# A change to a kernel

A Trainium2 kernel in raw Bass. Each change is traced through the code before it is run; then its result is given, and at the end why.

## The inputs

From the reference program:

~~~python
kernel_name = 'mk_xattn_ffn_d1_seqx_r8_9e6e47'
~~~

The reference program's inputs, by name, type and shape:

~~~text
x: float32 [16, 128, 256]
fside_S2_0: float32 [128]
ctx_2048: float32 [16, 128, 256]
L0_xattn_k: float32 [16, 256]
L0_ffn_Wg: float32 [16, 256]
L0_ffn_W1: float32 [16, 176, 256]
L0_ffn_W3: float32 [16, 176, 256]
L0_ffn_W2: float32 [16, 256, 176]
L0_ffn_Ws1: float32 [352, 256]
L0_ffn_Ws3: float32 [352, 256]
L0_ffn_Ws2: float32 [256, 352]
~~~

## The kernel

This version passes the check below. Parts that the changes do not touch are left out, as marked.

~~~python
from contextlib import ExitStack
import numpy as np
import concourse.bass as bass
from concourse import mybir
ALU = mybir.AluOpType
ACT = mybir.ActivationFunctionType
AX_X = mybir.AxisListType.X
F32 = mybir.dt.float32
BF16 = mybir.dt.bfloat16
I32 = mybir.dt.int32
U32 = mybir.dt.uint32
P = 128
B, D, L = 16, 128, 256
H, C = 16, 8
HH = H // 2
UNITS = B * D // P
LB = L // P
KV = HH * P
EPS = 1e-5
E, TOPK, G = 16, 4, 4
GE = E // G
TOP_G = 2
INTER = 176
HI = INTER // 2
# ... lines 25 to 31 stand in the diff
GT = 4
GROUPS = UNITS // GT
TB = GT
BATCHES = UNITS // TB
ROUTE0 = 6
# ... lines 37 to 43 stand in the diff
ROUND = float(3 << 22)
def build(nc, x_d, ctx_d, ctxt_d, ctxr_d, toep_d, bias_d, wg_d, w13_d, w2_d, ws13_d, ws2_d, out_d):
    rows_d = nc.dram_tensor("rows_scratch", ((E + 1) * REGION, ROW), F32, kind="Internal").ap()
    y_d = nc.dram_tensor("y_scratch", (TOPK * TOK + 2 * E * P, L), F32, kind="Internal").ap()
    with ExitStack() as ctx:
        def sb(name, shape, dt=F32):
            return ctx.enter_context(nc.sbuf_tensor(name, shape, dt))
        def sem(name):
            return ctx.enter_context(nc.semaphore(name))
        heads_ps = [ctx.enter_context(nc.psum_tensor(f"heads{i}", [P, 1024], F32)) for i in range(2)]
        bank = [heads_ps[i // 2][:, i % 2 * 512:(i % 2 + 1) * 512] for i in range(4)]
        bank += [ctx.enter_context(nc.psum_tensor(f"bank{i}", [P, 512], F32)) for i in range(4, 8)]
        w13 = sb("w13", [P, E, LB, 2 * INTER])
        ws13 = sb("ws13", [P, LB, 2, SW])
        ws2 = sb("ws2", [P, len(CHUNKS), L])
        w2 = sb("w2", [HI, E, 2, L])
# ... lines 60 to 70 left out
        resid = sb("resid", [P, UNITS, L])
        rows = sb("rows", [P, UNITS, ROW])
        xn_tr_all = sb("xn_tr_all", [P, UNITS, LB, P])
# ... lines 74 to 78 left out
        ident = sb("ident", [P, P])
# ... lines 80 to 83 left out
        before = sb("before", [P, P], BF16)
        ones = sb("ones", [P, P], BF16)
        low = sb("low", [P, G, G])
        io_e = sb("io_e", [P, E])
# ... lines 88 to 93 stand in the diff
        top_i = sb("top_i", [P, TB, 8], U32)
        sel_bf = sb("sel_bf", [P, UNITS, E], BF16)
# ... lines 96 to 101 stand in the diff
        wide_rep = ctx_rep[:].rearrange("p q h l -> p (q h l)")
        NE = TB * E
        SMALL = 160
        tmp = sb("route_tmp", [P, 13 * NE + SMALL])
# ... lines 106 to 111 stand in the diff
            cut[0] += n
            return tf[:, cut[0] - n:cut[0]]
        xg = [carve(ROW) for _ in range(DEPTH)]
        x_tr = [carve(L).rearrange("p (b n) -> p b n", b=LB) for _ in range(2)]
        act1 = [carve(INTER) for _ in range(2)]
        hid = [carve(INTER) for _ in range(2)]
        hid_tr = [carve(2 * P)[0:HI, :].rearrange("p (b n) -> p b n", b=2) for _ in range(2)]
        y_sb = [carve(L) for _ in range(DEPTH)]
        picked = carve(2 * DEPTH).rearrange("p (b i) -> p b i", i=2)
        act_s = [kv_flat[:, 3 * GT * P:4 * GT * P], prod[:, 0, 0:2, :].rearrange("p h l -> p (h l)")]
        hid_s = [mem.rearrange("p (c n) -> p c n", c=len(CHUNKS))
# ... lines 123 to 137 stand in the diff
        up_ps = [bank[i][:, 0:2 * INTER] for i in (0, 1)]
        ht_ps = [bank[i][0:HI, 0:2 * P].rearrange("p (b n) -> p b n", b=2) for i in (2, 3)]
        dn_ps = [bank[i][:, 0:L] for i in (4, 5)]
        xt_ps = [bank[i][:, 0:L].rearrange("p (b n) -> p b n", b=LB) for i in (6, 7)]
        wait_taken = sem("wait_taken")
        toep_in = [sem(f"toep_in{n}") for n in range(4)]
        bias_in, wg_in, wsh_in, w_in = sem("bias_in"), sem("wg_in"), sem("wsh_in"), sem("w_in")
        x_in = [sem(f"x_in{n}") for n in range(5)]
        ctr_in, cn_in, cr_in = ([sem(f"{n}{q}") for q in range(2)] for n in ("ctx_tr_in", "ctx_n_in", "ctx_rep_in"))
        const = sem("const")
        skipw_ready, sums_ready = sem("skipw_ready"), sem("sums_ready")
        m1, q1, e1, p1, b1 = sem("mean1"), sem("square1"), sem("vareps1"), sem("rstd1"), sem("shift1")
# ... lines 150 to 153 left out
        m2, q2, e2, p2, b2 = sem("mean2"), sem("square2"), sem("vareps2"), sem("rstd2"), sem("shift2")
        row_ready, xt_done, xnt_all = sem("row_ready"), sem("xt_done"), sem("xnt_all")
        logits_done, logits_ready = sem("logits_done"), sem("logits_ready")
        r = sem("route_step")
        counted, pad_ready, owners_ready, map_done = sem("counted"), sem("pad_ready"), sem("owners_ready"), sem("map_done")
        mx_sub, exp_done, sel_ready, rank_done, slots_ready, map_ready, placed = (
            sem("mx_sub"), sem("exp_done"), sem("sel_ready"), sem("rank_done"), sem("slots_ready"), sem("map_ready"), sem("placed"))
        scattered, padded = sem("scattered"), sem("padded")
        s_up, s_silu, s_hid, s_down = sem("shared_up"), sem("shared_silu"), sem("shared_hid"), sem("shared_down")
        rows_in = [sem(f"rows_in{b}") for b in range(DEPTH)]
        xtr_ps, xtr_ready, up_done, silu_done, hid_ready, ht_done, htr_ready, dn_done = (
            sem("xtr_ps"), sem("xtr_ready"), sem("up_done"), sem("silu_done"), sem("hid_ready"), sem("ht_done"),
# ... lines 166 to 172 stand in the diff
        def v_forward(q):
            part = v[:, q, :]
            return bass.AP(part.tensor, part.offset + P - 1, [list(part.ap[0]), [P, LB], [-1, P]])
        def at_least(eng, s, n):
            if isinstance(n, int) and n <= 0:
                return
# ... lines 179 to 193 stand in the diff
                sp.dma_start(resid[:, lo:hi, :], x_d[lo:hi].rearrange("u p l -> p u l")).then_inc(landed, 16)
            def load_tr(u):
                if u >= 2:
                    sp.wait_ge(kv_ready, u - 1)
                sp.dma_start(ctx_tr[:, u % 2, :, :].rearrange("p b n -> p (b n)"), ctxt_d[u]).then_inc(ctr_in[u % 2], 16)
            def load_n(u):
                if u >= 2:
                    sp.wait_ge(skip_ready, u - 1)
                    sp.wait_ge(vc_ready, u - 1)
                sp.dma_start(ctx_n[:, u % 2, :], ctx_d[u]).then_inc(cn_in[u % 2], 16)
# ... lines 204 to 242 left out
            sp.dma_start(rows_d[E * REGION:E * REGION + P], pad_row[:, 1, :]).then_inc(padded, 16)
            for e in range(E):
                at = sp.value_load(pad_at[0:1, e:e + 1], min_val=0, max_val=E * REGION)
                sp.dma_start(rows_d[bass.ds(at, P)], pad_row[:, 0, :]).then_inc(padded, 16)
            sp.wait_ge(map_ready, 1)
            sp.wait_ge(padded, 16 * (E + 1))
            def gather(t, b, before):
                if not (isinstance(t, int) and t < DEPTH):
                    sp.wait_ge(xtr_ps, t - (DEPTH - 1))
                    sp.wait_ge(taken, t - (DEPTH - 1))
                at = sp.value_load(tile_row[0:1, bass.ds(t, 1)], min_val=0, max_val=E * REGION)
# ... lines 254 to 264 stand in the diff
                for b in range(DEPTH):
                    sp.wait_ge(y_sent[b], sends[b])
                sp.dma_start(into.rearrange("p k u l -> p u (k l)"), y_v[:, bass.ds(u0, units), :]).then_inc(signal, 16)
            def store(i, u0, units):
                sp.wait_ge(finished, i + 1)
                sp.dma_start(out_d[bass.ds(u0, units)].rearrange("u p l -> p u l"), resid[:, bass.ds(u0, units), :]
                             ).then_inc(out_sent, 16)
            def gathers(m, lo, hi):
                for j in range(lo, hi):
                    gather(m * 8 + j, j % DEPTH, m * 2 + j // DEPTH)
# ... lines 275 to 304 stand in the diff
        @block.scalar
        def _(act):
            def moments(x, ln, u, m, sq, e):
# ... lines 308 to 409 left out
            def routed_step(t, b, before):
                p = b % 2
                silu(t, p)
                if not (isinstance(t, int) and t == LIVE - 1):
# ... lines 414 to 420 stand in the diff
        def _(pool):
            n = [0]
            def done(ins):
                n[0] += 1
                ins.then_inc(const, 1)
                pool.wait_ge(const, n[0])
# ... lines 427 to 457 left out
            def scatter(u, choices):
# ... lines 459 to 461 left out
                for k in choices:
                    pool.indirect_dma_start(
                        rows_d, bass.IndirectOffsetOnAxis(ap=slot_i[:, u, k:k + 1].bitcast(U32), axis=0),
                        rows[:, u, :], None).then_inc(scattered, 16)
            def routing_constants():
# ... lines 467 to 469 left out
                done(nc.gpsimd.memset(low[:], 1.0))
                done(nc.gpsimd.affine_select(out=low[:], in_=low[:], compare_op=ALU.is_gt, fill=0.0, base=0,
                                             pattern=[[1, G], [-1, G]], channel_multiplier=0))
                exact = dict(allow_small_or_imprecise_dtypes=True)
# ... lines 474 to 479 stand in the diff
                done(nc.gpsimd.memset(pad_row[:, :, 0:L + E], 0.0))
                done(nc.gpsimd.iota(pad_row[:, :, L + E:], [[E * P, 2], [P, E]], base=TOPK * TOK, channel_multiplier=1,
                                    **exact))
# ... lines 483 to 503 left out
            for u in range(UNITS - ROUTE0 - TB, UNITS):
                if u >= PACED:
                    pool.wait_ge(scattered, 16 * TOPK * u)
                scatter(u, range(TOPK))
            def send(t, b):
                pool.wait_ge(y_ready, t + 1)
                pool.wait_ge(dest_ready, t + 1)
                part(pool)
                pool.indirect_dma_start(
                    y_d, bass.IndirectOffsetOnAxis(ap=dest_i[b][:, 0:1].bitcast(U32), axis=0),
                    y_sb[b], None).then_inc(y_sent[b], 16)
# ... lines 515 to 522 stand in the diff
                dve.wait_ge(ctr_in[u % 2], 16 * (u // 2 + 1))
                dve.wait_ge(vt_ps, u + 1)
                if u >= 2:
                    dve.wait_ge(conv_done, 2 * (u - 1))
                nc.vector.tensor_tensor(
# ... lines 528 to 530 left out
                    .to_broadcast([P, LB * 2 * HH, C, C]), ALU.mult).then_inc(kv_ready, 1)
            def kv_half(par):
# ... lines 533 to 535 left out
                for blk in range(LB):
                    for m in range(2):
                        last = nc.vector.tensor_tensor(
# ... lines 539 to 573 left out
            def then(ins):
                n[0] += 1
                ins.then_inc(r, 1)
                dve.wait_ge(r, n[0])
# ... lines 578 to 603 left out
            def groups(b):
# ... lines 605 to 608 left out
                own = gm.unsqueeze(3).to_broadcast([P, TB, G, G])
# ... lines 610 to 623 left out
            def choose(b):
                for t in range(TB):
                    last = nc.vector.max(top8[:, t, :], te(5)[:, t, :])
                then(last)
                for t in range(TB):
                    last = nc.vector.max_index(top_i[:, t, :], top8[:, t, :], te(5)[:, t, :])
# ... lines 630 to 639 left out
            def places(b):
# ... lines 641 to 646 left out
                nc.vector.scalar_tensor_tensor(out[:, :, L + E:], te(8), 1.0,
                                               io_tok[:, tiles_of(b)].unsqueeze(2).to_broadcast([P, TB, E]),
                                               ALU.mult, ALU.add).then_inc(placed, 1)
# ... lines 650 to 653 left out
            def slots(b):
                wv = wide.rearrange("p (t k e) -> p t k e", k=TOPK, e=E)
                then(nc.vector.tensor_tensor(wv, onehot, te(2).unsqueeze(2).to_broadcast([P, TB, TOPK, E]),
                                             ALU.mult))
                slot_f = small(144, TB * TOPK)
                then(nc.vector.tensor_reduce(slot_f, wide.rearrange("p (n e) -> p n e", e=E), AX_X, ALU.add))
# ... lines 660 to 670 stand in the diff
                dve.wait_ge(counted, 1)
                then(nc.vector.tensor_copy(cnt, count_ps.rearrange("p t e -> p e t")))
                for at in range(0, E, TB):
                    last = nc.vector.tensor_tensor_scan(upto[:, at:at + TB, :].rearrange("p e u -> p (e u)"), go_on[:],
# ... lines 675 to 677 left out
                nc.vector.tensor_tensor(pad_at[:], upto[0:1, :, UNITS - 1], io_reg[0:1, :], ALU.add).then_inc(pad_ready, 1)
            def tile_starts():
                then(nc.vector.tensor_scalar(full, upto, 1.0 / P, ROUND, ALU.mult, ALU.add))
                then(nc.vector.tensor_scalar(full, full, ROUND, float(P), ALU.subtract, ALU.mult))
                then(nc.vector.tensor_tensor(short, full, upto, ALU.is_lt))
# ... lines 683 to 717 stand in the diff
                then(nc.vector.tensor_scalar(after, after, float(DEPTH), None, ALU.add))
                then(nc.vector.tensor_scalar(left, after, 1.0 / DEPTH, ROUND, ALU.mult, ALU.add))
                then(nc.vector.tensor_scalar(left, left, ROUND, float(DEPTH), ALU.subtract, ALU.mult))
                then(nc.vector.tensor_tensor(after, left, after, ALU.is_gt))
                then(nc.vector.scalar_tensor_tensor(left, after, -1.0 * DEPTH, left, ALU.mult, ALU.add))
                then(nc.vector.tensor_scalar(tile_row[:, TILES:].rearrange("p (i b) -> p i b", b=DEPTH), left, 16.0 / DEPTH, None,
# ... lines 724 to 730 stand in the diff
                b, stage = (u - ROUTE0) // TB, (u - ROUTE0) % TB
                if b >= 0 and stage == 0:
                    if b >= 1:
# ... lines 734 to 769 left out
            def hidden_shared(s):
                g, c = divmod(s, len(CHUNKS))
                rows_c = CHUNKS[c][1]
                dve.wait_ge(s_silu, s + 1)
                if g >= 2:
                    dve.wait_ge(s_down, GT * (g - 1))
                nc.vector.tensor_tensor(hid_s[g % 2][0:rows_c, c, :], act_s[s % 2][0:rows_c, :],
                                        bank[2 * (s % 2) + 1][0:rows_c, :], ALU.mult).then_inc(s_hid, 1)
            def add_z(u):
                dve.wait_ge(s_down, u + 1)
                nc.vector.tensor_tensor(resid[:, u, :], dn_ps[u % 2], resid[:, u, :], ALU.add).then_inc(z_added, 1)
            def take(t, b, before):
                src = xg[b]
                dve.wait_ge(rows_in[b], before * 16 + 16)
# ... lines 784 to 792 stand in the diff
            add_x(UNITS - 1)
            hidden_shared(0)
            keep_groups(2)
# ... lines 796 to 824 left out
            add_z(5)
            tile_starts()
            hidden_shared(7)
# ... lines 828 to 838 stand in the diff
            hidden_shared(10)
            hidden_shared(11)
            add_z(10)
# ... lines 842 to 844 left out
            def routed_step(t, b, before):
# ... lines 846 to 852 left out
            def add_part(i, to, mem, step):
                if step == 0:
                    nc.vector.tensor_tensor(mem[:, 0], mem[:, 0], mem[:, 1], ALU.add).then_inc(added, 1)
                if step == 1:
                    nc.vector.tensor_tensor(mem[:, 2], mem[:, 2], mem[:, 3], ALU.add).then_inc(added, 1)
                if step == 2:
                    dve.wait_ge(added, i * 3 + 2)
                    nc.vector.tensor_tensor(mem[:, 0], mem[:, 0], mem[:, 2], ALU.add).then_inc(added, 1)
                if step == 3:
                    dve.wait_ge(added, i * 3 + 3)
                    nc.vector.tensor_tensor(to, to, mem[:, 0], ALU.add).then_inc(finished, 1)
            def add_pair(i, u0, step):
# ... lines 865 to 892 stand in the diff
                pe.wait_ge(v_ready, u + 1)
                if u >= 1:
                    pe.wait_ge(kv_ready, u)
                for blk in range(LB):
                    last = nc.tensor.transpose(tr_ps[:, blk, :], v[:, u % 2, blk * P:(blk + 1) * P], ident[:])
                last.then_inc(vt_ps, 1)
            def convolve(u, par):
# ... lines 900 to 912 left out
                for i in range(HH // 2):
# ... lines 914 to 916 left out
                    last = nc.tensor.matmul(y_ps[par][:, i, P:], kv[:, q, 1, h * P:(h + 1) * P],
                                            toep[:, q * HH + h, 0:P], start=False, stop=True)
                last.then_inc(conv_done, 1)
            def sums(u, par):
# ... lines 921 to 925 left out
                for c in range(4):
                    last = nc.tensor.matmul(bank[4][32 * c:32 * c + 32, 0:L], sum_i[:, par, :],
# ... lines 928 to 936 left out
            def transpose_xn(u):
# ... lines 938 to 941 left out
                for blk in range(LB):
                    last = nc.tensor.transpose(xn_ps[:, blk, :], rows[:, u, blk * P:(blk + 1) * P], ident[:])
                last.then_inc(xt_done, 1)
            def router(u):
# ... lines 946 to 948 left out
                for blk in range(LB):
                    last = nc.tensor.matmul(logit_ps, xn_tr_all[:, u, blk, :], wg[:, blk, :],
                                            start=blk == 0, stop=blk == LB - 1)
                last.then_inc(logits_done, 1)
            def ranks(b):
# ... lines 954 to 960 left out
                for t in range(hi - 1):
                    to = max(t + 1, lo)
                    last = nc.tensor.matmul(rank_ps[b][:, to - lo:, :], ones[:],
# ... lines 964 to 988 left out
            def up(t, p, b):
                pe.reg_load(expert_of[b], tile_e[0:1, bass.ds(t, 1)])
                e = pe.snap(expert_of[b], min_val=0, max_val=E - 1)
# ... lines 992 to 997 stand in the diff
                                            start=blk == 0, stop=blk == LB - 1)
                last.then_inc(up_done, 1)
            def turn_h(w, p):
# ... lines 1001 to 1003 left out
                for c in range(2):
                    last = nc.tensor.transpose(ht_ps[p][:, c, :], hid[p][:, c * HI:(c + 1) * HI], ident[:])
                last.then_inc(ht_done, 1)
# ... lines 1007 to 1012 stand in the diff
                    last = nc.tensor.transpose(xt_ps[p][:, blk, :], src[:, blk * P:(blk + 1) * P], ident[:])
                last.then_inc(xtr_ps, 1)
            def tile_lists():
# ... lines 1016 to 1023 stand in the diff
                c0, rows_c = CHUNKS[c]
                if s >= 2:
                    pe.wait_ge(s_hid, s - 1)
                pe.wait_ge(xnt_all, GT * (g + 1))
                for w in range(2):
                    for blk in range(LB):
                        last = nc.tensor.matmul(
# ... lines 1031 to 1033 left out
                last.then_inc(s_up, 1)
            def down_shared(u):
                g, i = divmod(u, GT)
                pe.wait_ge(s_hid, len(CHUNKS) * (g + 1))
                if u >= 2:
                    pe.wait_ge(z_added, u - 1)
                for c, (_, rows_c) in enumerate(CHUNKS):
                    last = nc.tensor.matmul(dn_ps[u % 2], hid_s[g % 2][0:rows_c, c, i * P:(i + 1) * P],
                                            ws2[0:rows_c, c, :], start=c == 0, stop=c == len(CHUNKS) - 1)
                last.then_inc(s_down, 1)
            def down(t, p, b):
                e = pe.snap(expert_of[b], min_val=0, max_val=E - 1)
# ... lines 1046 to 1051 stand in the diff
                                            start=c == 0, stop=c == 1)
                last.then_inc(dn_done, 1)
            sums(UNITS - 1, 0)
# ... lines 1055 to 1088 left out
            def routed_step(t, b, before):
# ... lines 1090 to 1095 left out
                else:
                    if isinstance(t, int) and t < 4:
                        pe.wait_ge(z_added, UNITS - 3 + t)
# ... lines 1099 to 1105 stand in the diff
def kernel(x, fside_S2_0, ctx_2048, L0_xattn_k, L0_ffn_Wg, L0_ffn_W1, L0_ffn_W3, L0_ffn_W2, L0_ffn_Ws1, L0_ffn_Ws3,
           L0_ffn_Ws2):
    import concourse.bacc as bacc
# ... lines 1109 to 1132 left out
    ins = [nc.dram_tensor(n, a.shape, mybir.dt.from_np(a.dtype), kind="ExternalInput").ap() for n, a in arrays.items()]
# ... lines 1134 to 1138 left out
~~~

## The check

Each version is built for the chip and then run in the instruction-level simulator with its race detector on. The run must end, and the outputs must be finite and agree with the reference within bounds. A version can fail by a data race, a semaphore race, a deadlock, NaN or inf, wrong values, a read of memory that it has not written, or a refusal by the build. The simulator fills memory that was never written with NaN and refuses most reads of bytes that still belong to an earlier tile.

## Change 1, to the kernel above

~~~diff
--- before.py
+++ after.py
@@ -25,7 +25,9 @@
 NSH = 2
 TOK = B * D
 REGION = TOK + P
-TILES = TOK * TOPK // P + E
+TILES = TOK * TOPK // P + E // 2
+MIXED0, MIXED = 16, E // 2
+HALF = P // 2
 ROW = L + 2 * E
 SW = NSH * INTER
 CHUNKS = tuple((c, min(P, SW - c)) for c in range(0, SW, P))
@@ -37,7 +39,7 @@
 WARM_UP = 22
 WARM_ON = 10
 DEPTH = 4
-LIVE = TILES - 1
+LIVE = TILES
 PAIRS = UNITS // 2 - 1
 SPANS = tuple((2 * i, 2) for i in range(PAIRS)) + ((UNITS - 2, 1), (UNITS - 1, 1))
 PACED = 8
@@ -88,6 +90,7 @@
         go_on = sb("go_on", [P, TB * E])
         io_tok = sb("io_tok", [P, UNITS])
         io_p = sb("io_p", [P, 1])
+        io_2e = sb("io_2e", [P, MIXED])
         io_reg = sb("io_reg", [P, E])
         pad_row = sb("pad_row", [P, 2, ROW])
         top8 = sb("top8", [P, TB, 8])
@@ -96,6 +99,8 @@
         slot_i = sb("slot_i", [P, UNITS, TOPK], I32)
         tile_e = sb("tile_e", [1, TILES], I32)
         tile_need = sb("tile_need", [1, 2 * DEPTH], I32)
+        other_e = sb("other_e", [1, MIXED], I32)
+        other_row = sb("other_row", [1, MIXED], I32)
         tile_row = sb("tile_row", [1, TILES + len(SPANS) * DEPTH], I32)
         pad_at = sb("pad_at", [1, E], I32)
         kv_flat = kv[:].rearrange("p q b n -> p (q b n)")
@@ -106,6 +111,7 @@
         UE = UNITS * E
         by_expert = [kv_flat[:, 2048 + i * UE:2048 + (i + 1) * UE].rearrange("p (e u) -> p e u", u=UNITS) for i in range(5)]
         by_unit = [kv_flat[:, 2048 + i * UE:2048 + (i + 1) * UE].rearrange("p (u e) -> p u e", e=E) for i in range(5, 8)]
+        by_unit += [wide_rep[:, i * UE:(i + 1) * UE].rearrange("p (u e) -> p u e", e=E) for i in range(8)]
         tf = toep[:].rearrange("p h l -> p (h l)")
         cut = [0]
         def carve(n):
@@ -123,15 +129,25 @@
                  for mem in (wide_rep[:, 2560:2560 + 3 * GT * P], kv_flat[:, 0:3 * GT * P])]
         dest_i = [sb(f"dest_i{i}", [P, 1], I32) for i in range(DEPTH)]
         back = prod[:].rearrange("p g h l -> p (g h l)").rearrange("p (u k l) -> p k u l", k=TOPK, u=2)
-        back_last = [wide_rep[:, i * TOPK * L:(i + 1) * TOPK * L].rearrange("p (u k l) -> p k u l", k=TOPK, u=1)
-                     for i in range(2)]
+        xn_flat = xn_tr_all[:].rearrange("p u b n -> p (u b n)")
+        PAIR = 2 * TOPK * L
+        back_last = [wide_rep[:, i * PAIR:(i + 1) * PAIR].rearrange("p (u k l) -> p k u l", k=TOPK, u=2) for i in range(2)]
+        back_last += [xn_flat[:, i * TOPK * L:(i + 1) * TOPK * L].rearrange("p (u k l) -> p k u l", k=TOPK, u=1)
+                      for i in range(2)]
+        W13, W2 = LB * 2 * INTER, 2 * L
+        other_mem = ([xn_flat[:, i * (W13 + W2):(i + 1) * (W13 + W2)] for i in range(3)]
+                     + [ws13[:].rearrange("p b w n -> p (b w n)")[:, 0:W13 + W2]]
+                     + [kv_flat[:, i * (W13 + W2):(i + 1) * (W13 + W2)] for i in range(3)]
+                     + [rows[:].rearrange("p u r -> p (u r)")[:, 0:W13 + W2]])
+        other_w13 = [mem[:, 0:W13].rearrange("p (b n) -> p b n", b=LB) for mem in other_mem]
+        other_w2 = [mem[0:HI, W13:W13 + W2].rearrange("p (c n) -> p c n", c=2) for mem in other_mem]
         y_ps = [mem[:, :].rearrange("p (h l) -> p h l", l=L) for mem in heads_ps]
         o_ps = bank[4][:, 0:L]
         g_ps = bank[5][:, 0:L]
         tr_ps = bank[6][:, 0:L].rearrange("p (b n) -> p b n", b=LB)
         xn_ps = bank[7][:, 0:L].rearrange("p (b n) -> p b n", b=LB)
         logit_ps = bank[7][:, 256:256 + E]
-        map_ps = [bank[7][0:1, at:at + TILES] for at in (0, TILES, 2 * TILES)]
+        map_ps = [bank[7][0:1, at:at + TILES] for at in range(0, 5 * TILES, TILES)]
         rank_ps = [bank[i][:, at:at + NE].rearrange("p (t e) -> p t e", e=E) for i, at in
                    ((5, 256), (5, 256), (6, 0), (6, NE))]
         count_ps = bank[6][:, 256:256 + UNITS * E].rearrange("p (t e) -> p t e", e=E)
@@ -166,7 +182,8 @@
             sem("htr_ready"), sem("dn_done"))
         taken, dest_ready, z_added, y_ready = sem("taken"), sem("dest_ready"), sem("z_added"), sem("y_ready")
         y_sent = [sem(f"y_sent{b}") for b in range(DEPTH)]
-        back_in, last_in = sem("back_in"), [sem(f"last_in{i}") for i in range(2)]
+        back_in, last_in = sem("back_in"), [sem(f"last_in{i}") for i in range(4)]
+        other_in, others_in = sem("other_in"), [sem(f"others_in{b}") for b in range(DEPTH)]
         added, finished = sem("added"), sem("finished")
         out_sent = sem("out_sent")
         block = ctx.enter_context(nc.Block())
@@ -179,15 +196,19 @@
             eng.wait_ge(s, n)
         def part(eng):
             eng.sem_inc(wait_taken, 1)
-        def routed(eng, step):
+        def routed(eng, step, until):
             for t in range(2 * DEPTH):
                 step(t, t % DEPTH, t // DEPTH)
-            with eng.Fori(2, LIVE // DEPTH) as it:
+            for t in range(2 * DEPTH, until):
+                step(t, t % DEPTH, t // DEPTH)
+            with eng.Fori(until // DEPTH, LIVE // DEPTH - 1) as it:
                 for b in range(DEPTH):
                     step(it * DEPTH + b, b, it)
-            for t in range(LIVE // DEPTH * DEPTH, LIVE):
+            for t in range(LIVE - DEPTH, LIVE):
                 step(t, t % DEPTH, t // DEPTH)
-        C_IDENT, C_SUM, C_BLOCKS, C_ALL = 4, 5, 8, 20
+        def is_mixed(t):
+            return isinstance(t, int) and MIXED0 <= t < MIXED0 + MIXED
+        C_IDENT, C_SUM, C_BLOCKS, C_ALL = 4, 5, 8, 21
         @block.sync
         def _(sp):
             def load_x(lo, hi, landed):
@@ -254,11 +275,26 @@
                 if isinstance(t, int) and t < 2 * DEPTH:
                     need = sp.value_load(tile_need[0:1, t:t + 1], min_val=16 * TOPK * PACED, max_val=16 * TOPK * UNITS)
                     sp.wait_ge(scattered, need)
-                sp.dma_start(xg[b], rows_d[bass.ds(at, P)]).then_inc(rows_in[b], 16)
+                if is_mixed(t):
+                    sp.dma_start(xg[b][0:HALF], rows_d[bass.ds(at, HALF)]).then_inc(rows_in[b], 16)
+                    also = sp.value_load(other_row[0:1, t - MIXED0:t - MIXED0 + 1], min_val=0, max_val=E * REGION + HALF)
+                    sp.dma_start(xg[b][HALF:P], rows_d[bass.ds(also, HALF)]).then_inc(others_in[b], 16)
+                else:
+                    sp.dma_start(xg[b], rows_d[bass.ds(at, P)]).then_inc(rows_in[b], 16)
+            def load_other(g):
+                if g < 4:
+                    sp.wait_ge(s_up, GROUPS * len(CHUNKS))
+                elif g < 7:
+                    sp.wait_ge(s_down, UNITS)
+                e = sp.value_load(other_e[0:1, g:g + 1], min_val=0, max_val=E - 1)
+                sp.dma_start(other_w13[g].rearrange("p b n -> p (b n)"),
+                             w13_d[:, bass.ds(e, 1), :, :].rearrange("p a b n -> p (a b n)")).then_inc(other_in, 16)
+                sp.dma_start(other_w2[g].rearrange("p c n -> p (c n)"),
+                             w2_d[:, bass.ds(e, 1), :, :].rearrange("p a b n -> p (a b n)")).then_inc(other_in, 16)
             y_v = y_d[0:TOPK * TOK].rearrange("(u p k) l -> p u (k l)", k=TOPK, p=P)
             def sends_of(i, b):
                 return sp.value_load(tile_row[0:1, bass.ds(i * DEPTH + (TILES + b), 1)],
-                                     min_val=16, max_val=16 * (TILES // DEPTH))
+                                     min_val=16, max_val=16 * (LIVE // DEPTH))
             def read_back(i, u0, units, into, signal, sends=None):
                 if sends is None:
                     sends = [sends_of(i, b) for b in range(DEPTH)]
@@ -275,30 +311,29 @@
             for t in range(2 * DEPTH):
                 gather(t, t % DEPTH, t // DEPTH)
             sp.wait_ge(scattered, 16 * TOPK * UNITS)
-            with sp.Fori(1, 3) as m:
-                gathers(m, 0, 8)
-            gathers(3, 0, 3)
+            for g in range(MIXED):
+                gathers(1, g, g + 1)
+                load_other(g)
+            gathers(2, 0, 8)
+            gathers(3, 0, 8)
+            for b in range(DEPTH):
+                gathers(4, b, b + 1)
             read_back(0, 0, 2, back, back_in)
-            gathers(3, 3, 8)
-            with sp.Fori(4, 9) as m:
+            gathers(4, 4, 8)
+            with sp.Fori(5, 9) as m:
                 sends = []
                 for b in range(DEPTH):
                     gathers(m, b, b + 1)
-                    sends.append(sends_of(m - 3, b))
-                store(m - 4, m * 2 - 8, 2)
-                read_back(m - 3, m * 2 - 6, 2, back, back_in, sends)
+                    sends.append(sends_of(m - 4, b))
+                store(m - 5, m * 2 - 10, 2)
+                read_back(m - 4, m * 2 - 8, 2, back, back_in, sends)
                 gathers(m, 4, 8)
-            gathers(9, 0, 2)
-            store(5, 10, 2)
-            gathers(9, 2, 3)
-            read_back(6, 12, 2, back, back_in)
-            gathers(9, 3, 5)
-            read_back(7, 14, 1, back_last[0], last_in[0])
-            gathers(9, 5, 7)
-            read_back(8, 15, 1, back_last[1], last_in[1])
-            store(6, 12, 2)
-            store(7, 14, 1)
-            store(8, 15, 1)
+            for i in range(4):
+                read_back(5 + i, SPANS[5 + i][0], SPANS[5 + i][1], back_last[i], last_in[i])
+                if i == 0:
+                    store(4, 8, 2)
+            for i in range(4):
+                store(5 + i, SPANS[5 + i][0], SPANS[5 + i][1])
             sp.wait_ge(out_sent, 16 * len(SPANS))
             for b in range(DEPTH):
                 sp.wait_ge(y_sent[b], 16 * ((LIVE - 1 - b) // DEPTH + 1))
@@ -414,7 +449,7 @@
                     src_tr(t + 1, 1 - p)
                 if not (isinstance(t, int) and t < 2):
                     store_y(t - 2, p, (b - 2) % DEPTH, before if b >= 2 else before - 1)
-            routed(act, routed_step)
+            routed(act, routed_step, 2 * DEPTH)
             for t in range(LIVE - 2, LIVE):
                 store_y(t, t % 2, t % DEPTH, t // DEPTH)
         @block.gpsimd
@@ -474,6 +509,7 @@
                 done(nc.gpsimd.iota(io_e[:], [[1, E]], base=0, channel_multiplier=0, **exact))
                 done(nc.gpsimd.iota(io_tok[:], [[TOPK * P, UNITS]], base=-1, channel_multiplier=TOPK, **exact))
                 done(nc.gpsimd.iota(io_p[:], [[1, 1]], base=0, channel_multiplier=1, **exact))
+                done(nc.gpsimd.iota(io_2e[:], [[2, MIXED]], base=0, channel_multiplier=0, **exact))
                 done(nc.gpsimd.iota(io_reg[:], [[REGION, E]], base=0, channel_multiplier=0, **exact))
                 done(nc.gpsimd.memset(go_on[:], 1.0))
                 done(nc.gpsimd.memset(go_on[:].rearrange("p (t e) -> p t e", e=E)[:, :, 0:1], 0.0))
@@ -515,8 +551,6 @@
             with pool.Fori(0, LIVE // DEPTH) as it:
                 for b in range(DEPTH):
                     send(it * DEPTH + b, b)
-            for t in range(LIVE // DEPTH * DEPTH, LIVE):
-                send(t, t % DEPTH)
         @block.vector
         def _(dve):
             def kv_blocks(u):
@@ -660,11 +694,14 @@
                 nc.vector.tensor_copy(slot_i[:, tiles_of(b), :].rearrange("p t k -> p (t k)"), slot_f
                                       ).then_inc(slots_ready, 1)
             cnt, upto, full, short, first = by_expert
-            starts, place_of, owns = by_unit
+            starts, place_of, owns, alone, alone_of, owns_other, t0, t1, t2, t3 = by_unit[0:10]
             own = [tmp[:, i:i + 1] for i in range(8)]
+            lists = [tmp[:, i:i + 1] for i in range(8, 13)]
+            late, mixed, mine, sole, full_end, alone_end, blocks_of, dead_e = (tmp[:, i:i + 1] for i in range(16, 24))
             of_expert, so_far = tmp[:, 256:256 + E], tmp[:, 256 + E:256 + E + UNITS]
-            need = tmp[0:1, 16:16 + len(SPANS)]
-            after, left = (tmp[0:1, at:at + len(SPANS) * DEPTH].rearrange("p (i b) -> p i b", b=DEPTH) for at in (32, 96))
+            enough = tmp[:, 32:32 + MIXED]
+            need, full_to, alone_to, past = (tmp[0:1, 64 + i * 16:64 + i * 16 + len(SPANS)] for i in range(4))
+            after, left = (tmp[0:1, at:at + len(SPANS) * DEPTH].rearrange("p (i b) -> p i b", b=DEPTH) for at in (128, 192))
             def in_units(m):
                 return m.rearrange("p e u -> p u e")
             def rows_per_expert():
@@ -683,35 +720,81 @@
                 then(nc.vector.scalar_tensor_tensor(first, short, float(P), full, ALU.mult, ALU.add))
                 then(nc.vector.scalar_tensor_tensor(full, first, float(-P), cnt, ALU.add, ALU.add))
                 then(nc.vector.tensor_tensor(starts, in_units(full), in_units(upto), ALU.is_ge))
+                all_rows = upto[:, :, UNITS - 1:UNITS].to_broadcast([P, E, UNITS])
+                then(nc.vector.scalar_tensor_tensor(short, first, -1.0 * HALF, all_rows, ALU.add, ALU.is_ge))
+                then(nc.vector.tensor_tensor(alone, in_units(short), starts, ALU.mult))
+                then(nc.vector.tensor_tensor(starts, starts, alone, ALU.subtract))
+            def one_row(m):
+                return m.rearrange("p u e -> p (u e)")
             def tile_places():
-                then(nc.vector.tensor_tensor_scan(place_of.rearrange("p u e -> p (u e)"),
-                                                  go_on[:, 1:2].to_broadcast([P, UE]),
-                                                  starts.rearrange("p u e -> p (u e)"), -1.0, ALU.mult, ALU.add))
-                then(nc.vector.scalar_tensor_tensor(owns, place_of, io_p[:], starts, ALU.is_equal, ALU.mult))
+                nc.vector.tensor_tensor_scan(one_row(place_of), go_on[:, 1:2].to_broadcast([P, UE]), one_row(starts), -1.0,
+                                             ALU.mult, ALU.add)
+                then(nc.vector.tensor_tensor_scan(one_row(alone_of), go_on[:, 1:2].to_broadcast([P, UE]), one_row(alone), 0.0,
+                                                  ALU.mult, ALU.add))
+            def mixed_places():
+                then(nc.vector.tensor_scalar(enough, io_2e[:], alone_of[:, UNITS - 1, E - 1:E], None, ALU.is_lt))
+                then(nc.vector.tensor_reduce(blocks_of, enough, AX_X, ALU.add))
+                nc.vector.tensor_scalar(mixed, io_p[:], MIXED0 - 0.5, None, ALU.is_gt)
+                then(nc.vector.scalar_tensor_tensor(late, io_p[:], -1.0 * MIXED0, blocks_of, ALU.add, ALU.is_ge))
+                nc.vector.scalar_tensor_tensor(mine, late, blocks_of, io_p[:], ALU.mult, ALU.subtract)
+                then(nc.vector.tensor_tensor(mixed, mixed, late, ALU.subtract))
+                then(nc.vector.scalar_tensor_tensor(mine, mixed, 1024.0, mine, ALU.mult, ALU.subtract))
+                then(nc.vector.tensor_scalar(sole, io_p[:], 2.0, 1.0 - 2 * MIXED0, ALU.mult, ALU.add))
+                then(nc.vector.tensor_scalar(own[7], sole, 1.0, None, ALU.add))
             def tile_owners():
-                a, c = (m.rearrange("p e u -> p (e u)").rearrange("p (u e) -> p u e", e=E) for m in (full, short))
-                nc.vector.tensor_tensor(a, owns, io_e[:].unsqueeze(1).to_broadcast([P, UNITS, E]), ALU.mult)
-                then(nc.vector.scalar_tensor_tensor(c, in_units(first), -1.0 * (P + E * REGION), owns, ALU.add, ALU.mult))
-                nc.vector.tensor_reduce(own[0], a.rearrange("p u e -> p (u e)"), AX_X, ALU.add)
-                nc.vector.tensor_reduce(own[1], c.rearrange("p u e -> p (u e)"), AX_X, ALU.add)
-                then(nc.vector.scalar_tensor_tensor(own[2], io_p[:], -1.0, place_of[:, UNITS - 1, E - 1:E],
-                                                    ALU.add, ALU.subtract))
+                then(nc.vector.scalar_tensor_tensor(owns, place_of, mine, starts, ALU.is_equal, ALU.mult))
+                nc.vector.scalar_tensor_tensor(t0, alone_of, sole, alone, ALU.is_equal, ALU.mult)
+                then(nc.vector.scalar_tensor_tensor(t1, alone_of, own[7], alone, ALU.is_equal, ALU.mult))
+                nc.vector.tensor_reduce(own[2], one_row(t1), AX_X, ALU.add)
+                nc.vector.tensor_tensor(owns_other, owns, t1, ALU.add)
+                then(nc.vector.tensor_tensor(owns, owns, t0, ALU.add))
+                every = io_e[:].unsqueeze(1).to_broadcast([P, UNITS, E])
+                for i, who in enumerate((owns, owns_other)):
+                    nc.vector.tensor_tensor(t0 if i == 0 else t2, who, every, ALU.mult)
+                    last = nc.vector.scalar_tensor_tensor(t1 if i == 0 else t3, in_units(first), -1.0 * (P + E * REGION), who,
+                                                          ALU.add, ALU.mult)
+                    then(last)
+                nc.vector.tensor_reduce(own[0], one_row(t0), AX_X, ALU.add)
+                nc.vector.tensor_reduce(own[1], one_row(t1), AX_X, ALU.add)
+                nc.vector.tensor_reduce(own[3], one_row(t2), AX_X, ALU.add)
+                nc.vector.tensor_reduce(own[4], one_row(t3), AX_X, ALU.add)
+                nc.vector.tensor_reduce(own[5], one_row(owns), AX_X, ALU.add)
+                then(nc.vector.tensor_reduce(own[6], one_row(owns_other), AX_X, ALU.add))
+            def tile_lists_of():
+                past_full = float(TOK * TOPK // P)
+                then(nc.vector.tensor_scalar(dead_e, io_p[:], past_full - 0.5, None, ALU.is_gt))
+                nc.vector.tensor_scalar(own[7], io_p[:], past_full + E - 1, None, ALU.subtract)
+                nc.vector.tensor_scalar(lists[0], own[5], -1.0, 1.0, ALU.mult, ALU.add)
+                then(nc.vector.tensor_scalar(lists[3], own[6], -1.0, 1.0, ALU.mult, ALU.add))
+                then(nc.vector.tensor_tensor(dead_e, dead_e, own[7], ALU.mult))
+                then(nc.vector.tensor_scalar(dead_e, dead_e, E - 1.0, None, ALU.add))
+                nc.vector.scalar_tensor_tensor(lists[0], lists[0], dead_e, own[0], ALU.mult, ALU.add)
+                nc.vector.scalar_tensor_tensor(lists[3], lists[3], dead_e, own[3], ALU.mult, ALU.add)
+                nc.vector.scalar_tensor_tensor(lists[1], own[0], float(REGION), own[1], ALU.mult, ALU.add)
+                nc.vector.scalar_tensor_tensor(lists[4], own[3], float(REGION), own[4], ALU.mult, ALU.add)
                 nc.vector.tensor_scalar(of_expert, io_e[:], own[0], None, ALU.is_equal)
-                nc.vector.scalar_tensor_tensor(own[3], own[2], 0.0, own[0], ALU.max, ALU.add)
-                nc.vector.tensor_scalar(own[6], own[1], float(P + E * REGION), None, ALU.add)
-                then(nc.vector.scalar_tensor_tensor(own[4], own[0], float(REGION), own[1], ALU.mult, ALU.add))
+                nc.vector.tensor_scalar(own[7], own[2], -1.0 * HALF, float(HALF), ALU.mult, ALU.add)
+                then(nc.vector.tensor_scalar(own[6], own[1], float(P + E * REGION), None, ALU.add))
+                then(nc.vector.tensor_tensor(lists[4], lists[4], own[7], ALU.add))
             def tile_ends():
                 a = full.rearrange("p e u -> p (e u)").rearrange("p (u e) -> p u e", e=E)
                 then(nc.vector.tensor_tensor(a, in_units(upto), of_expert.unsqueeze(1).to_broadcast([P, UNITS, E]), ALU.mult))
                 then(nc.vector.tensor_reduce(so_far, a, AX_X, ALU.add))
                 then(nc.vector.tensor_scalar(so_far, so_far, own[6], None, ALU.is_lt))
                 then(nc.vector.tensor_reduce(own[7], so_far, AX_X, ALU.add))
-                nc.vector.tensor_scalar(own[5], own[7], float(PACED - 1), float(UNITS - 1), ALU.max, ALU.min
+                nc.vector.tensor_scalar(lists[2], own[7], float(PACED - 1), float(UNITS - 1), ALU.max, ALU.min
                                         ).then_inc(owners_ready, 1)
             def last_sends():
                 for (u0, units), at in zip(SPANS, range(len(SPANS))):
-                    last = nc.vector.tensor_copy(need[:, at:at + 1], place_of[0:1, u0 + units - 1, E - 1:E])
+                    nc.vector.tensor_copy(full_to[:, at:at + 1], place_of[0:1, u0 + units - 1, E - 1:E])
+                    last = nc.vector.tensor_copy(alone_to[:, at:at + 1], alone_of[0:1, u0 + units - 1, E - 1:E])
                 then(last)
+                then(nc.vector.tensor_scalar(past, full_to, MIXED0 - 0.5, None, ALU.is_gt))
+                then(nc.vector.scalar_tensor_tensor(need, past, blocks_of[0:1], full_to, ALU.mult, ALU.add))
+                then(nc.vector.tensor_scalar(past, alone_to, 0.5, None, ALU.is_gt))
+                then(nc.vector.tensor_scalar(alone_to, blocks_of[0:1].to_broadcast([1, len(SPANS)]), MIXED0 - 1.0, None, ALU.add))
+                then(nc.vector.tensor_tensor(past, past, alone_to, ALU.mult))
+                then(nc.vector.tensor_tensor(need, need, past, ALU.max))
                 then(nc.vector.tensor_tensor(after, need.unsqueeze(2).to_broadcast([1, len(SPANS), DEPTH]),
                                              io_e[0:1, 0:DEPTH].unsqueeze(1).to_broadcast([1, len(SPANS), DEPTH]),
                                              ALU.subtract))
@@ -724,7 +807,10 @@
                                              ALU.mult))
             def tile_map():
                 dve.wait_ge(map_done, 1)
-                then(nc.vector.tensor_copy(tile_e[:], map_ps[0]))
+                nc.vector.tensor_copy(tile_e[:], map_ps[0])
+                some = slice(MIXED0, MIXED0 + MIXED)
+                nc.vector.tensor_copy(other_e[:], map_ps[3][:, some])
+                then(nc.vector.tensor_scalar(other_row[:], map_ps[4][:, some], float(E * REGION), None, ALU.add))
                 nc.vector.tensor_scalar(tile_need[:], map_ps[2][:, 0:2 * DEPTH], 1.0, 16.0 * TOPK, ALU.add, ALU.mult)
                 nc.vector.tensor_scalar(tile_row[:, 0:TILES], map_ps[1], float(E * REGION), None, ALU.add).then_inc(map_ready, 1)
             for u in range(UNITS):
@@ -784,9 +870,14 @@
                 if not (isinstance(t, int) and t < DEPTH):
                     dve.wait_ge(dest_ready, t + (1 - DEPTH))
                 e = dve.value_load(tile_e[0:1, bass.ds(t, 1)], min_val=0, max_val=E - 1)
-                nc.vector.tensor_copy(picked[:, b, :].unsqueeze(2),
-                                      src[:, L:].rearrange("p (i e) -> p i e", e=E)[:, :, bass.ds(e, 1)]
-                                      ).then_inc(taken, 1)
+                gates = src[:, L:].rearrange("p (i e) -> p i e", e=E)
+                if is_mixed(t):
+                    dve.wait_ge(others_in[b], (t - MIXED0) // DEPTH * 16 + 16)
+                    nc.vector.tensor_copy(picked[0:HALF, b, :].unsqueeze(2), gates[0:HALF, :, bass.ds(e, 1)])
+                    e = dve.value_load(other_e[0:1, t - MIXED0:t - MIXED0 + 1], min_val=0, max_val=E - 1)
+                    nc.vector.tensor_copy(picked[HALF:P, b, :].unsqueeze(2), gates[HALF:P, :, bass.ds(e, 1)]).then_inc(taken, 1)
+                else:
+                    nc.vector.tensor_copy(picked[:, b, :].unsqueeze(2), gates[:, :, bass.ds(e, 1)]).then_inc(taken, 1)
             def place(t, b, before):
                 at_least(dve, y_sent[b], before * 16)
                 nc.vector.tensor_copy(dest_i[b][:, 0:1], picked[:, b, 1:2]).then_inc(dest_ready, 1)
@@ -828,11 +919,13 @@
             add_z(6)
             add_z(7)
             tile_places()
+            mixed_places()
+            hidden_shared(8)
             tile_owners()
-            hidden_shared(8)
+            tile_lists_of()
             tile_ends()
+            hidden_shared(9)
             last_sends()
-            hidden_shared(9)
             tile_map()
             add_z(8)
             add_z(9)
@@ -865,28 +958,24 @@
                 if step == 0:
                     dve.wait_ge(back_in, i * 16 + 16)
                 add_part(i, resid[:, bass.ds(u0, 2), :], back, step)
-            def add_last(i, steps):
-                for step in steps:
-                    if step == 0:
-                        dve.wait_ge(last_in[i], 16)
-                    add_part(PAIRS + i, resid[:, 2 * PAIRS + i:2 * PAIRS + i + 1, :], back_last[i], step)
+            def add_last(i):
+                u0, units = SPANS[5 + i]
+                dve.wait_ge(last_in[i], 16)
+                for step in range(TOPK):
+                    add_part(5 + i, resid[:, u0:u0 + units, :], back_last[i], step)
             def steps(m, lo, hi, pair=None, u0=None):
                 for j in range(lo, hi):
                     routed_step(m * 8 + j, j % DEPTH, m * 2 + j // DEPTH)
                     if pair is not None and 1 <= j <= 4:
                         add_pair(pair, u0, j - 1)
-            steps(0, 0, 8)
-            with dve.Fori(1, 3) as m:
+            for m in range(4):
                 steps(m, 0, 8)
-            steps(3, 0, 8, 0, 0)
-            with dve.Fori(4, 9) as m:
-                steps(m, 0, 8, m - 3, m * 2 - 6)
-            steps(9, 0, 6, 6, 12)
-            add_last(0, (0, 1))
-            steps(9, 6, 7)
-            add_last(0, (2, 3))
+            with dve.Fori(4, 8) as m:
+                steps(m, 0, 8, m - 4, m * 2 - 8)
+            steps(8, 0, 8, 4, 8)
             copy_h(LIVE - 1, (LIVE - 1) % 2)
-            add_last(1, range(TOPK))
+            for i in range(4):
+                add_last(i)
         @block.tensor
         def _(pe):
             def transpose_v(u):
@@ -992,6 +1081,17 @@
                 if not (isinstance(t, int) and t < 2):
                     pe.wait_ge(hid_ready, t - 1)
                 pe.wait_ge(xtr_ready, t + 1)
+                if is_mixed(t):
+                    g = t - MIXED0
+                    pe.wait_ge(other_in, 32 * (g + 1))
+                    for blk in range(LB):
+                        nc.tensor.matmul(up_ps[p][0:HALF], x_tr[p][:, blk, 0:HALF],
+                                         w13[:, bass.ds(e, 1), blk, :].rearrange("p a n -> p (a n)"),
+                                         start=blk == 0, stop=blk == LB - 1)
+                        last = nc.tensor.matmul(up_ps[p][HALF:P], x_tr[p][:, blk, HALF:P], other_w13[g][:, blk, :],
+                                                start=blk == 0, stop=blk == LB - 1)
+                    last.then_inc(up_done, 1)
+                    return
                 for blk in range(LB):
                     last = nc.tensor.matmul(up_ps[p], x_tr[p][:, blk, :],
                                             w13[:, bass.ds(e, 1), blk, :].rearrange("p a n -> p (a n)"),
@@ -1007,6 +1107,8 @@
             def turn_x(t, p, b, before):
                 src = xg[b]
                 pe.wait_ge(rows_in[b], before * 16 + 16)
+                if is_mixed(t):
+                    pe.wait_ge(others_in[b], (t - MIXED0) // DEPTH * 16 + 16)
                 if not (isinstance(t, int) and t < 2):
                     pe.wait_ge(xtr_ready, t - 1)
                 for blk in range(LB):
@@ -1016,8 +1118,8 @@
                 pe.wait_ge(owners_ready, 1)
                 pe.wait_ge(logits_ready, UNITS)
                 pe.wait_ge(xnt_all, UNITS)
-                for i in range(3):
-                    last = nc.tensor.transpose(map_ps[i], tmp[0:TILES, 3 + i:4 + i], ident[0:TILES, 0:TILES])
+                for i in range(5):
+                    last = nc.tensor.transpose(map_ps[i], tmp[0:TILES, 8 + i:9 + i], ident[0:TILES, 0:TILES])
                 last.then_inc(map_done, 1)
             def up_shared(s):
                 g, c = divmod(s, len(CHUNKS))
@@ -1046,6 +1148,15 @@
                 if not (isinstance(t, int) and t < 2):
                     pe.wait_ge(y_ready, t - 1)
                 pe.wait_ge(htr_ready, t + 1)
+                if is_mixed(t):
+                    for c in range(2):
+                        nc.tensor.matmul(dn_ps[p][0:HALF], hid_tr[p][:, c, 0:HALF],
+                                         w2[:, bass.ds(e, 1), c, :].rearrange("p a n -> p (a n)"),
+                                         start=c == 0, stop=c == 1)
+                        last = nc.tensor.matmul(dn_ps[p][HALF:P], hid_tr[p][:, c, HALF:P], other_w2[t - MIXED0][:, c, :],
+                                                start=c == 0, stop=c == 1)
+                    last.then_inc(dn_done, 1)
+                    return
                 for c in range(2):
                     last = nc.tensor.matmul(dn_ps[p], hid_tr[p][:, c, :],
                                             w2[:, bass.ds(e, 1), c, :].rearrange("p a n -> p (a n)"),
@@ -1099,7 +1210,7 @@
                     down(t - 2, p, (b - 2) % DEPTH)
                 if not (isinstance(t, int) and t == 0):
                     turn_h(t - 1, 1 - p)
-            routed(pe, routed_step)
+            routed(pe, routed_step, MIXED0 + MIXED + DEPTH)
             turn_h(LIVE - 1, (LIVE - 1) % 2)
             for t in range(LIVE - 2, LIVE):
                 down(t, t % 2, t % DEPTH)
~~~

### Trace

**Step 1: the hunks in order.**
- Constants: TILES 80 to 72, LIVE 79 to 72, new MIXED0=16, MIXED=8, HALF=64.
- SBUF: `io_2e`, `other_e`, `other_row` added; seven of the eight new `by_unit` slices of `wide_rep` are used.
- `back_last` becomes four buffers. `other_mem` is eight buffers over `xn_flat`, `ws13`, `kv_flat` and `rows`.
- `map_ps` grows from three to five rows in bank 7.
- Semaphores: `last_in` x4, one `other_in`, `others_in` x4. C_ALL becomes 21.
- `routed` takes `until`; its static tail is the last four tiles.
- SP: half gathers, `load_other`, new gather, read-back and store schedule.
- Pool: one more iota; the send tail is removed.
- DVE: tile ownership with half tiles, `take` in two halves, new step schedule.
- PE: mixed `up`, `turn_x` and `down`; five transposes.

**Step 2: tile count.** TOK*TOPK/P = 64. With b large partials and a small ones, the total is 64 - Σr/128 + b + ceil(a/2). Since Σr > 64b, this is below 72.5, so at most 72 tiles. A small-tile count of at most 16 gives at most 8 mixed blocks. Both fit.

**Step 3: carved space.** W13+W2 = 704+512 = 1216. Three take 3648 of the 4096 elements of `xn_flat`, and likewise of `kv_flat` (2*LB*KV is 4096 if shaped as its slices use it). `ws13` has 1408; `rows` has 16*288 = 4608. `wide_rep` tables end at 2048, below `hid_s[0]` at 2560. Scratch in `tmp`: lists 8 to 12, scalars 16 to 23, `enough` 32 to 39, `need` and its peers 64 to 120, `after` 128 to 163, `left` 192 to 227, `of_expert` from 256. No overlap.

**Step 4: bank 7.** Five rows of 72 end at column 360 of 512. Columns 256 to 271 hold `logit_ps`. Is a logit still unread? `pe.wait_ge(logits_ready, UNITS)` closes it.

**Step 5: tile tables.** `alone` marks a start with first-64 >= total rows. With A small tiles, `enough` counts 0,2,.. < A, giving ceil(A/2). `mine` is p before 16, unreachable (plus 1024) on mixed positions, and p - blocks after them. `sole` = 2(p-16)+1, `own[7]` one more. An odd A leaves the second half empty: `own[2]`=0, row E*REGION+64, expert 15. Dead tiles p>=64 take expert p-64, so their pad destinations stay distinct. A full tile in positions 16 to 23 has `owns_other` = `owns` and adds 64, which is its own second half. The values are right, and `then` separates dependent operations.

**Step 6: `last_sends`.** A full index above 15 gets blocks added, and any small start raises need to blocks+15. For need 71, b=3, the send count is 18, the new maximum 16*18. In bounds.

**Step 7: loop counts.** SP gathers 8+8+8+8+8 and m=5..8: 72. DVE: 4 static m, 4 in the loop, then m=8: 72. PE: static to 27, loop it=7..16, tail 68 to 71. Act: static to 7, loop 2..16, tail. Pool: 18*4. `down(t-2)` reaches 23 at t=25, still static.

**Step 8: can SP and DVE deadlock on read-back?** Need for pair i is at most 8i+31; SP has issued gather 8i+35 and DVE waits after step 8i+33. The former schedule had 8i+23 against 8i+27 and 8i+25, so the slack is unchanged. `store(m - 5)` waits for `finished` before `read_back(m - 4)` refills `back`. Parts of the `routed_step` bodies are left out, but the distances are preserved.

**Step 9: overwriting by `load_other`.** g<4 waits for s_up 12 = 4*3, the last readers of `xn_tr_all` and `ws13` among the shared matmuls. g 4 to 6 wait for s_down 16, which follows all `s_hid`, so `act_s[0]` and `hid_s[1]` are dead. The tables in `kv_flat` precede `map_ready`. g=7 uses `rows` after `scattered` reaches 1024. Closed. `back_last[2]` and `[3]` overlay weights read at tiles 16 and 17, but SP has passed xtr_ps waits near 68 by then, and PE matmuls complete in program order.

**Step 10: half gathers.** Tiles 16 to 19 want others_in[b] >= 16, tiles 20 to 23 want 32. The second increment on one b is issued only after `taken` and `xtr_ps` prove the first was waited for. This counting is sound.

**Step 11: `other_in`.** SP issues, for g = 0..7, two DMAs each `.then_inc(other_in, 16)`. PE waits `pe.wait_ge(other_in, 32 * (g + 1))` at tile 16+g. Is load g complete before load g+1 adds to the semaphore? Between them SP runs `gathers(1, g+1, g+2)`, waiting for xtr_ps >= 6+g and taken >= 6+g. These concern tiles near 6 to 12; PE's first `other_in` wait is at tile 16. `s_up` and `s_down` also say nothing of the load. SP never waits on `other_in`. So none of these waits orders the increments of load g+1 after those of load g or after PE's wait for 32.

The Trainium skill's DMA page says a DMA's semaphore is raised by up to 16 engines finishing independently, that completion is not FIFO per issuing queue, and that two in-flight DMAs sharing a semaphore can let a wait pass early. Here a 32 on `other_in` does not by itself say which loads' increments make it up: increments of g=1 can stand in for some of g=0's. The two DMAs of one g sharing a count would be harmless if 32 were the whole total; the intermediate thresholds 32, 64, .. 224 are not. Only 256 is unambiguous.

Does some line pace it? For `scattered` the kernel does so: `pool.wait_ge(scattered, 16 * TOPK * u)`. For `other_in` no such line exists, and the SP region is printed.

**Step 12: operands.** `up_ps[p][HALF:P]` starts at partition 64, M=64, a legal column tile. The two interleaved `start` groups share a bank but not a quadrant; the skill's PSUM page clears bits per bank and quadrant. `picked[HALF:P]` has input and output both at 64. The small added tensors do not threaten space visibly.

**Step 13: weighing.** Arithmetic, schedule and memory reuse hold. The unpaced shared `other_in` with intermediate thresholds is present on every schedule, because no ordering exists between load g+1's increments and the wait for load g. The ambiguous wait is itself a fault. The forecast is that the race detector reports a semaphore race on `other_in`.

Verdict before the run: it fails with a semaphore race (chance of passing: 7 in 100).

### Result

The version failed with a semaphore race.

~~~text
SemaphoreRace: PE (I-8427) waits for semaphore $194 other_in >= 32, which can be met by SP (I-655) (incremented it to 32) and also by SP (I-906) (incremented it to 256): on hardware the wait may pass after either.
~~~

## Trying a fix

Step 11 found this: PE (I-8427)'s 32 is tile 16's threshold, SP (I-655) a load of g=0, and SP (I-906)'s 256 the last of g=7. A repair must order later increments after the counted ones; an SP wait in `load_other` does so without spending further semaphores.

~~~diff
--- before.py
+++ after.py
@@ -283,4 +283,5 @@
                     sp.dma_start(xg[b], rows_d[bass.ds(at, P)]).then_inc(rows_in[b], 16)
             def load_other(g):
+                at_least(sp, other_in, 32 * g)
                 if g < 4:
                     sp.wait_ge(s_up, GROUPS * len(CHUNKS))
~~~

Before load g, SP now waits for 32 * g, the full total of all earlier loads. Increments of g and later therefore follow those that PE's waits for 32 to 32 * g count, and 256 is the whole sum. The new wait needs only DMAs already issued, so it closes no cycle with PE or DVE; `at_least` skips g=0. The remaining risk is a second fault in left-out lines or the overlaid buffers. Chance of passing: 83 in 100.

The patched version passed the check.

The run confirms that the pacing removes the race and that SP's wait does not deadlock, in the simulator only (the patched version was not run on a chip). It cures the fault: load g starts after all earlier loads have landed. It gives up the overlap between loads of different g, and SP holds later gathers behind that wait. The change's mixed tiles stay whole. The "must" of the attempt was too strict: a repair may also order each later load after PE's wait, or give each load its own semaphore.

## Why change 1 failed

The rule behind the message is this: a wait for at least a count races with an increment that it did not count but that could help to meet it in place of a counted one, unless that increment is ordered after the wait or after the increments that were counted. In change 1 the loads of g=1 to g=7 are ordered neither after PE's wait for 32 nor after the two loads of g=0.

The patched line supplies the second of these orders.

The trace in hindsight. The verdict and the predicted kind of failure were right. Step 11 decided it, and the message agrees with its thresholds.

One side figure in step 8 is inexact. In the former schedule only the pairs read back in the loop had SP at gather 8i+27. Pair 0 was read back after `gathers(3, 0, 3)`, that is after gather 26, and pair 6 after gather 74, or 8i+26. The slack on SP's side is therefore one tile larger than before for pair 0, not unchanged, and the step's conclusion stands.

Recounted: at most 72 tiles; bank 7 rows ending at column 360; 3 * 1216 = 3648 of 4096; read-back distances 8i+31, 8i+35 and 8i+33; `xtr_ps` thresholds 6 to 12.

The pass of the patched version bears out, for the simulator, the inputs drawn and its schedule, the `others_in` counts, the overlays, the tile tables and the read-back schedule. Step 8 leaned on `routed_step` bodies that are partly left out, and step 9 on shared-matmul and router lines that are not all printed.

To carry over. When a change adds a stream of DMAs on one semaphore and the consumer waits for intermediate multiples, look for a line that makes the issuer wait for load g's consumption or completion before it issues load g+1. Waits on unrelated earlier tiles do not supply that order.
